# A change to a kernel

A Trainium2 kernel in raw Bass for eight cores. Each change is traced through the code before it is run; then its result is given, and at the end why.

## The inputs

From the reference program:

~~~python
kernel_name = 'mk_decoder_preln_d1_seqx_r8_8889a7'
~~~

The reference program's inputs, by name, type and shape, before any split over the cores:

~~~text
x: float32 [8, 256, 256]
ctx_2048: float32 [8, 1601, 256]
L0_attn_Wq: float32 [256, 2048]
L0_attn_Wk: float32 [256, 512]
L0_attn_Wv: float32 [256, 512]
L0_attn_Wo: float32 [2048, 256]
L0_xattn_q_w: float32 [256, 256]
L0_xattn_q_b: float32 [256]
L0_xattn_k_w: float32 [256, 256]
L0_xattn_k_b: float32 [256]
L0_xattn_v_w: float32 [256, 256]
L0_xattn_v_b: float32 [256]
L0_xattn_k_img_w: float32 [256, 256]
L0_xattn_k_img_b: float32 [256]
L0_xattn_v_img_w: float32 [256, 256]
L0_xattn_v_img_b: float32 [256]
L0_xattn_o_w: float32 [256, 256]
L0_xattn_o_b: float32 [256]
L0_xattn_norm_q_w: float32 [256]
L0_xattn_norm_k_w: float32 [256]
L0_xattn_norm_k_img_w: float32 [256]
L0_ffn_Wr: float32 [256, 8]
L0_ffn_Wg: float32 [8, 256, 256]
L0_ffn_Wu: float32 [8, 256, 256]
L0_ffn_Wd: float32 [8, 256, 256]
~~~

## The kernel

This version passes the check below. Parts that the changes do not touch are left out, as marked.

~~~python
import concourse.bass as bass
from concourse import mybir
from contextlib import ExitStack
F32 = mybir.dt.float32
BF16 = mybir.dt.bfloat16
F32R = mybir.dt.float32r
I32 = mybir.dt.int32
ALU = mybir.AluOpType
ACT = mybir.ActivationFunctionType
X_AXIS = mybir.AxisListType.X
P = 128
CORES, S, D = 8, 256, 256
NT = S // P
FT = D // P
LN_EPS, RMS_EPS = 1e-5, 1e-6
HQ, HKV, HD, WIN = 16, 4, 128, 64
NBLK = S // WIN
NSTEP = NBLK * 2
P_RING = 4
NH, XD = 16, 16
N_TXT, N_IMG = 1344, 257
NKEY = N_TXT + N_IMG
KT_TILES = -(-NKEY // P)
LAST = NKEY - (KT_TILES - 1) * P
MIX = N_TXT // P
HALF = N_TXT - MIX * P
NG = 4
HH = NH // 2
PHASES = [(0, 0), (1, 0), (0, 1), (1, 1)]
NPH = len(PHASES)
XSTEP = NPH * KT_TILES
PARTS = [(0, 0), (1, 0), (2, 0), (0, 1), (1, 1), (0, 2), (1, 2)]
QSLOT = [(0, 3), (3, 5), (5, 7)]
NPART = len(PARTS)
KROWS = XD * NPART
XROWS = KROWS + 2
MAXN = N_TXT // 3
MAX_CHUNKS = [(0, MAXN), (MAXN, MAXN), (2 * MAXN, MAXN), (N_TXT, N_IMG)]
NCHK = len(MAX_CHUNKS)
NO_SCORE = -3e38
XP_RING = 3
KW_RING = 3
CHUNKS = [(0, 2), (2, 4), (4, 6), (6, 8), (8, 10), (10, 11), (11, 13)]
NCH = len(CHUNKS)
NORM_BATCHES = [(0, 6), (6, 13)]
VW = XD + 1
E, F = 8, 256
W_OWN = 4
W_RAW = 2
NEWTON = 3
def kinds_of(t):
    return [(0, 0, P)] if t < MIX else [(0, 0, HALF), (1, HALF, P)] if t == MIX else [(1, 0, key_count(t))]
def chunk_of(t):
    return next((j, t - t0) for j, (t0, t1) in enumerate(CHUNKS) if t0 <= t < t1)
def v_slots(t):
    return (t,) if t < MIX else (MIX, MIX + 1) if t == MIX else (t + 1,)
def key_count(t):
    return LAST if t == KT_TILES - 1 else P
def chunk_keys(j):
    return CHUNKS[j][0] * P, min(CHUNKS[j][1] * P, NKEY)
def key_kinds(j):
    k0, k1 = chunk_keys(j)
    return [(w, max(k0, a), min(k1, b)) for w, a, b in ((0, 0, N_TXT), (1, N_TXT, NKEY)) if max(k0, a) < min(k1, b)]
COPIED = [(0, 2, 3, 5, 6), (3,), (3,), (3,)]
COPIES = [(ph, h) for ph in range(NPH) for h in COPIED[ph]]
def maxima(ph):
    out, behind = [], []
    for h in range(HH):
        units = [("mx", ph, h, c) for c in range(NCHK)]
        out += units[:2] + behind + units[2:]
        behind = [("hm", ph, h)] if h in COPIED[ph] else []
    return out + behind
FRONT = [(("ak", 0), 0), (("ak", 1), 1), (("aq", 0), 1), (("aq", 1), 1), (("ak", 2), 1), (("ak", 3), 2), (("vt", 0), 1), (("vt", 1), 0),
         (("aq", 2), 1), (("aq", 3), 2), (("aq", 4), 1), (("kind",), 0), (("aq", 5), 1), (("aq", 6), 0), (("aq", 7), 0)]
class Context:
    def __init__(self):
        self.made, self.squared = 0, 0
        self.after = [(6, g) for g in ([("kr", 0)], [], [("sc", 0)], [("kt", 0), ("sc", 1), ("ks", 0)],
                                       [("kp", 0), ("kt", 1), ("sc", 2), ("ks", 1)], [("kp", 1), ("kt", 2), ("ks", 2)])]
        self.after += [(13, g) for g in ([("kr", 1), ("kp", 2)], [], [("sc", 3)], [("kt", 3), ("sc", 4)],
                                         [("ks", 3), ("kt", 4), ("sc", 5)], [("ks", 4), ("kt", 5), ("kp", 3), ("sc", 6)],
                                         [("ks", 5), ("kt", 6), ("kp", 4)], [("ks", 6), ("kp", 5)],
                                         [("kp", 6), ("krow",)] + [("kd", g) for g in range(NG)])]
    def product(self):
        t = self.made
        self.made += 1
        j, i = chunk_of(t)
        last = t + 1 == CHUNKS[j][1]
        return [("kv", t)] + self.squares(t) + ([("ct", j + 2)] if last and j + 2 < NCH else [])
    def squares(self, until):
        out = [("sq", t) for t in range(self.squared, until)]
        self.squared = until
        return out
    def next(self):
        if not self.after or self.after[0][0] > self.made:
            return []
        need, group = self.after.pop(0)
        return (self.squares(need) if self.squared < need else []) + group
def schedule():
    context = Context()
    ev = [("ln",), ("ct", 0)] + context.product() + [("xt",), ("ct", 1)]
    for e, keys in FRONT:
        for _ in range(keys):
            ev += context.product()
        ev += [e] + context.next()
    early = maxima(0)
    def some(n):
        return [early.pop(0) for _ in range(min(n, len(early)))]
    behind = {3: [("o", 0, 0), ("o", 0, 1)], 4: [("o", 0, 2), ("o", 0, 3), ("x1", 0)], 5: [("xa", 0), ("xT", 0)], 6: [("q", 0), ("qsq", 0)],
              7: [("qr", 0)]}
    for i in range(-2, NSTEP):
        ev += [("n", i)] if i >= 0 else []
        ev += [("s", i + 2)] if i + 2 < NSTEP else []
        ev += [("v", i - 1)] if i == 4 else []
        ev += [("e", i + 1)] if 0 <= i + 1 < NSTEP else []
        ev += [("t", i)] if i >= 0 else []
        ev += [("v", i - 1)] if i >= 1 and i != 4 else []
        ev += context.next() + behind.get(i, [])
    while context.after:
        ev += context.next()
    ev += [("o", 1, 0), ("o", 1, 1), ("v", NSTEP - 1), ("qx", 0, 0), ("qx", 0, 1)]
    ev += [("o", 1, 2), ("qx", 0, 2), ("qx", 0, 3)] + some(8) + [("o", 1, 3)] + some(4) + [("x1", 1)]
    ev += some(5) + [("warm", 4, 5), ("xa", 1)] + some(2) + [("xT", 1)] + some(2) + [("q", 1), ("qsq", 1)]
    for e in some(len(early)):
        ev += [e] + ([("warm", 4, 1)] if e[0] == "mx" else [])
    ev += [("mred", 0), ("warm", 4, 13), ("mpost", 0), ("warm", 4, 8), ("qr", 1), ("wd", 0), ("wd", 1), ("wrd",), ("xb", 0), ("xb", 1)]
    mid = {s: [] for s in range(XSTEP)}
    end = {s: [] for s in range(XSTEP + 1)}
    for ph in range(1, NPH):
        s0, s1 = max(0, KT_TILES * (ph - 1) - 3), KT_TILES * ph - 3
        units = maxima(ph)
        for i, e in enumerate(units):
            at, part = divmod(i * (s1 - s0) * 3 // len(units), 3)
            (mid if part == 0 else end)[s0 + at].append(e)
        end[s1 - 1] += [("mred", ph)]
        end[s1] += [("mpost", ph)]
    for at, steps in ((2, [("qx", 1, 0), ("qx", 1, 1)]), (4, [("qx", 1, 2), ("qx", 1, 3)])):
        end[at] += steps
    for ph in range(NPH - 1):
        mid[KT_TILES * (ph + 1) + 2] += [("otr", ph)]
    for at, steps in ((30, [("atr", 0)]), (31, [("oproj", 0), ("ln3", 0)]), (34, [("ln3a", 0)]), (35, [("cT", 0)])):
        end[at] += steps
    for e, at in ((0, 9), (1, 17), (2, 25), (3, 33), (4, 40), (5, 45)):
        end[at] += [("ws", e), ("wd", e + W_RAW)]
    end[45] += [("wr",)]
    for s in range(XSTEP):
        ev += [("st", s)] + mid[s]
        if s:
            ev += [("pv", s - 1)]
        if s and s % KT_TILES == 0:
            ev += [("oev", s // KT_TILES - 1)]
        ev += end[s]
    ev += [("pv", XSTEP - 1), ("oev", NPH - 1), ("warm", 0, 3), ("otr", NPH - 1), ("warm", 0, 6), ("atr", 1), ("warm", 0, 2),
           ("oproj", 1), ("warm", 0, 18), ("ln3", 1), ("cT", 1), ("warm", 0, 3)]
    ev += [("gu", 0), ("router",), ("hi", 0), ("gates",)]
    for e in range(1, E - 1):
        ev += [("gu", e)] + ([("dn", e - 1)] if e < E - 2 else []) + [("hi", e)] + ([("ws", e + W_OWN + 1)] if e <= 2 else [])
    ev += [("gu", E - 1), ("dn", E - 3), ("hi", E - 1), ("dn", E - 2)] + [("dl", t) for t in range(NT)]
    return ev
SCHEDULE = schedule()
MISC1 = dict.fromkeys(("ct", "kv", "kt", "xT", "q", "qx", "mx", "mpost"), (6, 7))
MISC3 = dict.fromkeys(("mx", "mpost", "xT", "q", "qx", "otr", "atr", "oproj", "cT"), (4, 5, 7))
BANKS = [MISC1 | dict.fromkeys(("xt", "ak", "aq", "vt", "v"), (4, 5)) | {"s": (0, 1), "t": (2, 3)},
         MISC1 | {"v": (4,), "o": (5,), "s": (0, 1), "t": (2, 3), "mx": (0, 1, 2, 3)},
         MISC3 | {"st": (0, 2), "gu": (0, 2), "router": (7,), "dn": (4, 5), "dl": (5, 0)}]
O_BANK = 6
def bank_uses():
    used, turn, place, stretch, before = [0] * 8, {}, {}, 0, None
    for e in SCHEDULE:
        if e[0] == ("o", "st")[min(stretch, 1)] and stretch < 2:
# ... lines 171 to 181 left out
PLACE, USED_BEFORE = bank_uses()
def decoder_layer(nc, a, out):
    ctx = ExitStack()
    with ctx:
        def sb(name, shape, dt=F32, stack=ctx):
            return stack.enter_context(nc.sbuf_tensor(name, shape, dt))
        def sem(name):
            return ctx.enter_context(nc.semaphore(name))
        X = sb("X", [P, NT, D])
# ... lines 191 to 211 left out
        KS = [m[:, :].bitcast(BF16).rearrange("p (g h n) -> p g h n", g=2, h=4) for m in (ks01_made, ks23_wq)]
        QS = sb("QS", [P, NG, 4, S], BF16)
# ... lines 214 to 221 left out
        q_rstd = sb("q_rstd", [P, NT])
        xmax = sb("xmax", [P, NPH, HH, NCHK])
        mtop = sb("mtop", [P, 2, HH])
        mneg = sb("mneg", [P, 2 * HH])
        mT = sb("mT", [2 * HH, P], BF16)
        junk = sb("junk", [P, D])
        with ExitStack() as sa:
            XT = sb("XT", [P, FT, S], stack=sa)
            xT = XT
            made = ks01_made
            at = [k * FT * 2 * D for k in range(6)]
            xkv_w = [made[:, at[i]:at[i + 1]].rearrange("p (f n) -> p f n", f=FT) for i in range(2)]
            ctxT = made[:, at[2]:at[3]].rearrange("p (r f n) -> p r f n", r=2, f=FT)
            xkv_b = [made[:, at[3] + 2 * D * i:at[3] + 2 * D * (i + 1)] for i in range(2)]
            wk = made[:, at[4]:at[5]].rearrange("p (f n) -> p f n", f=FT)
            XN = made[:, at[5]:at[5] + NT * D].rearrange("p (t n) -> p t n", t=NT)
            maskf = made[:, at[5] + NT * D:at[5] + NT * D + 3 * P].rearrange("p (m n) -> p m n", m=3)
            kp = sb("kp", [P, 3, FT, NKEY], BF16, stack=sa)
            wq = ks23_wq[:, 0:FT * HQ * HD].rearrange("p (f n) -> p f n", f=FT)
            wv_vt = ks23_wq[:, FT * HQ * HD:FT * HQ * HD + FT * HKV * HD + HKV * S]
            wv = wv_vt[:, 0:FT * HKV * HD].rearrange("p (f n) -> p f n", f=FT)
            VT = wv_vt[:, FT * HKV * HD:].rearrange("p (h n) -> p h n", h=HKV)
            kw = wv_vt[:, 0:KW_RING * FT * 2 * P].rearrange("p (r f n) -> p r f n", r=KW_RING, f=FT)
            wo = sb("wo", [P, HQ, D], stack=sa)
            QT = sb("QT", [P, NBLK, HQ, WIN], stack=sa)
            KT = sb("KT", [P, HKV, S], stack=sa)
            V = sb("V", [P, 3, HKV * HD], stack=sa)
            PA = sb("PA", [P, P_RING, 512], stack=sa)
            PT = sb("PT", [P, 2, 512], stack=sa)
            OT = sb("OT", [P, HQ, S], stack=sa)
            mask = sb("mask", [P, 3, 4, P], BF16, stack=sa)
            rowmax = sb("rowmax", [P, P_RING, 4], stack=sa)
            negmax = sb("negmax", [P, P_RING, 4], stack=sa)
            rowsum = sb("rowsum", [P, P_RING, 4], stack=sa)
            rowinv = sb("rowinv", [P, P_RING, 4], stack=sa)
            norm_k = sb("norm_k", [P, 2, FT], stack=sa)
            ctxk = sb("ctxk", [P, KT_TILES, D], stack=sa)
            kindf = OT[0:2, :, :].rearrange("p h n -> p (h n)")[:, 0:NKEY]
            kind = qparts[0:2, :, :, :, :].rearrange("p u h i d -> p (u h i d)")[:, 0:NKEY]
            sumsq = sb("sumsq", [P, KT_TILES], stack=sa)
            k_rstd = sb("k_rstd", [P, KT_TILES], stack=sa)
        with ExitStack() as sc:
            attnT = sb("attnT", [P, FT, S], stack=sc)
            XN3 = sb("XN3", [P, NT, D], stack=sc)
            XT3 = sb("XT3", [P, 2, FT, S], F32R, stack=sc)
            silu = sb("silu", [P, 2, FT * S], stack=sc)
            hf = sb("hf", [P, 2, FT * S], stack=sc)
            hT = sb("hT", [P, 2, 2, FT, S], F32R, stack=sc)
            PX = sb("PX", [P, XP_RING, 2, 512], stack=sc)
            Osb = sb("Osb", [P, 2, S], stack=sc)
            copied = sb("copied", [P, 2, NCHK - 1, MAXN], BF16, stack=sc)
            attn = sb("attn", [P, NT, D], stack=sc)
            oinv = sb("oinv", [P, 2, 2, 4], stack=sc)
            otmp = sb("otmp", [P, 2, 64], stack=sc)
            wr = sb("wr", [P, FT, E], stack=sc)
            wrp = sb("wrp", [P, 2, FT, E], F32R, stack=sc)
            tri = sb("tri", [P, E, E], stack=sc)
            w3 = sb("w3", [P, W_RAW, 3, FT, F], stack=sc)
            w3p = [sb(f"w3p{k}", [P, 2, 3, FT, F], F32R, stack=sc) for k in range(W_OWN)] + w3p
            logit = sb("logit", [P, NT, E], stack=sc)
            prob = sb("prob", [P, NT, E], stack=sc)
            beats = sb("beats", [P, NT, E, E], stack=sc)
            ties = sb("ties", [P, NT, E, E], stack=sc)
            rank = sb("rank", [P, NT, E], stack=sc)
            gate = sb("gate", [P, NT, E], stack=sc)
            top = sb("top", [P, NT], stack=sc)
            topsum = sb("topsum", [P, NT], stack=sc)
        psum = ctx.enter_context(nc.psum_tensor("psum", [P, 8, 512], F32))
        bank = [psum[:, b, :] for b in range(8)]
        bank_full = [sem(f"bank_full{b}") for b in range(8)]
        bank_free = [sem(f"bank_free{b}") for b in range(8)]
        chain, pool_chain = sem("chain"), sem("pool_chain")
        load_x, load_ident, load_mask = sem("load_x"), sem("load_ident"), sem("load_mask")
        load_k, load_v, load_o = sem("load_k"), sem("load_v"), sem("load_o")
        load_q = [sem(f"load_q{q}") for q in range(4)]
        load_kind, load_norm, load_xq, load_xo = sem("load_kind"), sem("load_norm"), sem("load_xq"), sem("load_xo")
        load_xkv = [sem("load_xkv_txt"), sem("load_xkv_img")]
        load_kvb = [sem("load_kvb_txt"), sem("load_kvb_img")]
        exp_first = sem("exp_first")
        ctx_loaded = [sem(f"ctx_loaded{i}") for i in range(4)]
        const_ready = sem("const_ready")
        sums_cleared = sem("sums_cleared")
        v_init = sem("v_init")
        kind_cast, kind_rows = sem("kind_cast"), sem("kind_rows")
        xn_ready = sem("xn_ready")
        a_negmax, a_norm = sem("a_negmax"), sem("a_norm")
        sq_done, k_root, k_scaled = sem("sq_done"), sem("k_root"), sem("k_scaled")
        k_first, k_second, k_split = sem("k_first"), sem("k_second"), sem("k_split")
        ks_loaded = [sem(f"ks_loaded{g}") for g in range(NG)]
        b_xn, x_biased = sem("b_xn"), sem("x_biased")
        b_stats, b_root, q_root = sem("b_stats"), sem("b_root"), sem("q_root")
        qsq_done, q_parts, q_copied = sem("qsq_done"), sem("q_parts"), sem("q_copied")
        copied_part, copied_max = sem("copied_part"), sem("copied_max")
        mneg_ready, m_rows = sem("mneg_ready"), sem("m_rows")
        pv_done, o_evac, o_scaled = sem("pv_done"), sem("o_evac"), sem("o_scaled")
        c_stats, c_root = sem("c_stats"), sem("c_root")
        load_w = [sem(f"load_w{i}") for i in range(W_RAW)]
        load_r, wr_split = sem("load_r"), sem("wr_split")
        w_hi, w_late, w_lo = sem("w_hi"), sem("w_late"), sem("w_lo")
        c_xn, c_xhi, c_shift, c_exp = sem("c_xn"), sem("c_xhi"), sem("c_shift"), sem("c_exp")
        c_silu, c_hhi, c_hlo = sem("c_silu"), sem("c_hhi"), sem("c_hlo")
        stored = sem("stored")
        block = ctx.enter_context(nc.Block())
        def wait_full(eng, *e):
            b, n = PLACE[e]
            eng.wait_ge(bank_full[b], n + 1)
        def wait_read(eng, *e):
            b, n = PLACE[e]
            eng.wait_ge(bank_free[b], n + 1)
        def wait_all_read(eng, steps):
            last = {}
            for e in steps:
                b, n = PLACE[e]
                last[b] = max(last.get(b, 0), n + 1)
            for b, n in sorted(last.items()):
                eng.wait_ge(bank_free[b], n)
        def link_on(eng, semaphore):
            count = [0]
            def link(ins):
                count[0] += 1
                ins.then_inc(semaphore, 1)
                eng.wait_ge(semaphore, count[0])
            return link
        @block.sync
        def _(sp):
            def load_heads(w, n, h0, h1, done):
                sp.dma_start(w[:, :, h0 * HD:h1 * HD],
                             a[n][:, h0 * HD:h1 * HD].rearrange("(f p) n -> p f n", p=P)).then_inc(done, 16)
            def wt(name):
                return a[name].rearrange("(f p) n -> p f n", p=P)
            c_ = a["ctx"]
            def load_text(t0, t1, done):
                sp.dma_start(ctxk[:, t0:t1, :], c_[N_IMG + t0 * P:N_IMG + t1 * P, :].rearrange("(t p) d -> p t d", p=P)).then_inc(done, 16)
            def load_kv(i, s):
                sp.dma_start(xkv_w[i][:, :, 0:D], wt(f"wT_k{s}")).then_inc(load_xkv[i], 16)
                sp.dma_start(xkv_w[i][:, :, D:2 * D], wt(f"wT_v{s}")).then_inc(load_xkv[i], 16)
            def load_kv_bias(i, s):
                sp.dma_start(xkv_b[i][:, 0:D], a[f"L0_xattn_k{s}_b"].partition_broadcast(P)).then_inc(load_kvb[i], 16)
                sp.dma_start(xkv_b[i][:, D:2 * D], a[f"L0_xattn_v{s}_b"].partition_broadcast(P)).then_inc(load_kvb[i], 16)
# ... lines 361 to 391 left out
            for e in SCHEDULE:
# ... lines 393 to 401 left out
                elif kind_ == "kd":
                    g = arg[0]
                    half, r = divmod(g, 2)
                    for i, (pk, _) in enumerate(PARTS):
                        sp.dma_start(KS[half][XD * i:XD * (i + 1), r, :, :], kp[64 * r:64 * r + 64, pk, half, :]).then_inc(ks_loaded[g], 16)
                elif kind_ == "mpost":
                    wait_read(sp, *e)
                    half, qt = PHASES[arg[0]]
                    sp.dma_start(QS[KROWS:XROWS, 2 * half:2 * half + 2, :, qt * P:(qt + 1) * P].rearrange("p g h n -> p (g h) n"),
                                 mT[:, :]).then_inc(m_rows, 16)
                elif kind_ == "wrd":
                    sp.dma_start(wr[:, :, :], a["L0_ffn_Wr"].rearrange("(f p) n -> p f n", p=P)).then_inc(load_r, 16)
                    sp.dma_start(tri[:, :, :], a["c_tri"]).then_inc(load_r, 16)
                elif kind_ == "wd":
                    ex = arg[0]
                    if ex == 0:
                        wait_read(sp, "o", NT - 1)
                        for g in range(NG):
                            sp.wait_ge(ks_loaded[g], 16 * NPART)
                    if ex >= W_RAW:
                        sp.wait_ge(w_lo, ex - W_RAW + 1)
                    for j, n in enumerate(("L0_ffn_Wg", "L0_ffn_Wu", "L0_ffn_Wd")):
                        sp.dma_start(w3[:, ex % W_RAW, j, :, :], a[n][ex].rearrange("(f p) n -> p f n", p=P)).then_inc(load_w[ex % W_RAW], 16)
            for t in range(NT):
                wait_read(sp, "dl", t)
# ... lines 427 to 429 left out
        def _(pe):
            def product(dst, stationary, moving, first, last):
                for k, (s_, m_) in enumerate(((0, 0), (0, 1), (1, 0))):
                    mm = pe.matmul(dst, stationary(s_), moving(m_), start=first and k == 0, stop=last and k == 2)
                return mm
            def project(dst, w, head):
                for f in range(FT):
                    mm = pe.matmul(dst, w[:, f, head * HD:(head + 1) * HD], XT[:, f, :], start=(f == 0), stop=(f == FT - 1))
                return mm
            pe.wait_ge(load_ident, 16)
            OBv = bank[O_BANK].rearrange("p (k q) -> p k q", k=2)
            for e in SCHEDULE:
                kind_, arg = e[0], e[1:]
                e = e[:2] if kind_ == "o" else e
                if e in PLACE:
# ... lines 445 to 447 left out
                    dst, done = bank[b], bank_full[b]
                if kind_ == "warm":
                    b, n = arg
                    if b == 4:
# ... lines 452 to 577 left out
                elif kind_ == "mx":
# ... lines 579 to 585 left out
                    pe.matmul(dst[:, 0:kn], QS[0:KROWS, g, h % 4, qt * P:(qt + 1) * P], KS[half][0:KROWS, h // 4, h % 4, k0:k0 + kn],
                              start=True, stop=True).then_inc(done, 1)
                elif kind_ == "mpost":
                    pe.wait_ge(mneg_ready, arg[0] + 1)
                    pe.transpose(dst[0:2 * HH, 0:P], mneg[:, :], ident[:, :]).then_inc(done, 1)
# ... lines 591 to 605 left out
                elif kind_ == "pv":
# ... lines 607 to 616 left out
                    for v in v_slots(t):
                        for h in range(HH):
                            gg, r = divmod(h, 4)
                            mm = pe.matmul(OBv[32 * r:32 * r + VW, v // (MIX + 1), gg * P:(gg + 1) * P], Vc[0:kn, v, HH * half + h, :],
                                           PX[0:kn, s % XP_RING, gg, r * P:(r + 1) * P],
                                           start=(v == 0 and gg == 0), stop=(v == KT_TILES and gg == 1), skip_group_check=True,
                                           tile_position=(0, 32 * r))
# ... lines 624 to 684 left out
        def _(act):
# ... lines 686 to 688 left out
            for e in SCHEDULE:
# ... lines 690 to 694 left out
                if kind_ == "xt":
                    wait_full(act, *e)
                    act.activation(XT[:, :, :], src_f, ACT.Copy).then_inc(done, 1)
                elif kind_ == "kind":
                    act.wait_ge(load_kind, 16)
                    act.activation(kind, kindf, ACT.Copy).then_inc(kind_cast, 1)
                elif kind_ == "aq":
                    k = arg[0]
                    wait_full(act, *e)
                    act.activation(QT[:, :, 2 * k:2 * k + 2, :].rearrange("p b h q -> p h b q"),
                                   src.rearrange("p (h b q) -> p h b q", h=2, b=NBLK), ACT.Copy).then_inc(done, 1)
                elif kind_ == "e":
                    i = arg[0]
# ... lines 708 to 712 left out
                    for q in range(4):
                        ins = act.activation(PA[:, i % P_RING, q * P:(q + 1) * P], src[:, q * P:(q + 1) * P], ACT.Exp,
                                             bias=negmax[:, i % P_RING, q:q + 1], scale=1.0 / HD,
                                             accum_out=rowsum[:, i % P_RING, q:q + 1])
                    ins.then_inc(done, 1)
                elif kind_ == "t":
                    i = arg[0]
                    wait_full(act, *e)
                    if i >= 2:
                        wait_full(act, "v", i - 2)
                    act.activation(PT[:, i % 2, :], src, ACT.Copy).then_inc(done, 1)
                elif kind_ == "ct":
                    k0, k1 = chunk_keys(arg[0])
                    wait_full(act, *e)
                    act.activation(ctxT[:, arg[0] % 2, :, 0:k1 - k0], src_f[:, :, 0:k1 - k0], ACT.Copy).then_inc(done, 1)
                elif kind_ == "sq":
                    t = arg[0]
                    kn = key_count(t)
                    wait_read(act, "kv", t)
                    if t:
                        act.wait_ge(sq_done, t)
                    act.activation(junk[0:kn, :], ctxk[0:kn, t, :], ACT.Square, accum_out=sumsq[0:kn, t:t + 1]).then_inc(sq_done, 1)
                elif kind_ == "kt":
                    j = arg[0]
                    k0, k1 = chunk_keys(j)
                    wait_full(act, *e)
                    if j == 0:
                        act.wait_ge(load_norm, 64)
                    for w, s0, s1 in key_kinds(j):
                        for f in range(FT):
                            part = src_f[:, f, s0 - k0:s1 - k0]
                            ins = act.activation(kp[:, 0, f, s0:s1], part, ACT.Copy, scale=norm_k[:, w, f:f + 1])
                    ins.then_inc(k_first, 1)
                elif kind_ == "kp":
                    j = arg[0]
                    k0, k1 = chunk_keys(j)
                    wait_read(act, "kt", j)
                    act.activation(kp[:, 1, :, k0:k1], kw[:, j % KW_RING, :, 0:k1 - k0], ACT.Copy).then_inc(k_second, 1)
                elif kind_ == "xT":
                    u = arg[0]
                    wait_full(act, *e)
                    act.activation(xT[:, :, u * P:(u + 1) * P], src[:, 0:D].rearrange("p (f n) -> p f n", f=FT), ACT.Copy).then_inc(done, 1)
                elif kind_ == "qsq":
                    u = arg[0]
                    wait_read(act, "q", u)
                    if u == 0:
                        act.wait_ge(sq_done, KT_TILES)
                    else:
                        act.wait_ge(qsq_done, u)
                    act.activation(junk[:, :], qraw[:, u, :], ACT.Square, accum_out=sumsq_q[:, u:u + 1]).then_inc(qsq_done, 1)
                elif kind_ == "qr":
                    u = arg[0]
                    for i, (s0, s1) in enumerate(QSLOT):
                        act.wait_ge(q_parts, 3 * u + i + 1)
                        act.activation(qparts[:, u, :, s0 + 1:s1, :],
                                       qparts[:, u, :, s0:s0 + 1, :].to_broadcast([P, NH, s1 - s0 - 1, XD]), ACT.Copy).then_inc(q_copied, 1)
                elif kind_ == "qx":
                    u, g = arg
                    wait_full(act, *e)
                    act.activation(QS[0:KROWS, g, :, u * P:(u + 1) * P], src[0:KROWS, :].rearrange("p (h n) -> p h n", h=4),
                                   ACT.Copy).then_inc(done, 1)
                elif kind_ == "mx" and arg[:2] in COPIES and arg[2] < NCHK - 1:
                    i = COPIES.index(arg[:2])
                    wait_full(act, *e)
                    if i >= 2:
                        act.wait_ge(copied_max, i - 1)
                    act.activation(copied[:, i % 2, arg[2], :], src[:, 0:MAXN], ACT.Copy).then_inc(done, 1)
                elif kind_ == "st":
                    s = arg[0]
                    kn = key_count(s % KT_TILES)
                    wait_full(act, *e)
                    if s >= XP_RING:
                        act.wait_ge(pv_done, s - XP_RING + 1)
                    act.activation(PX[0:kn, s % XP_RING, :, :], psum[0:kn, b:b + 2, :], ACT.Exp, scale=float(XD) ** -0.5).then_inc(done, 1)
                elif kind_ == "oev":
                    g = arg[0]
                    act.wait_ge(pv_done, KT_TILES * (g + 1))
                    if g:
                        wait_full(act, "otr", g - 1)
                    act.activation(Osb[:, :, :], bank[O_BANK].rearrange("p (k q) -> p k q", k=2), ACT.Copy).then_inc(o_evac, 1)
                elif kind_ == "atr":
                    wait_full(act, *e)
                    act.activation(attnT[:, :, arg[0] * P:(arg[0] + 1) * P], src[:, 0:D].rearrange("p (f n) -> p f n", f=FT), ACT.Copy).then_inc(done, 1)
                elif kind_ == "wr":
                    act.wait_ge(load_r, 32)
                    act.activation(wrp[:, 0, :, :], wr[:, :, :], ACT.Copy).then_inc(wr_split, 1)
                elif kind_ == "ws" and arg[0] >= W_OWN + 2:
                    ex = arg[0]
                    act.wait_ge(load_w[ex % W_RAW], 48 * (ex // W_RAW + 1))
                    wait_full(act, "st", XSTEP - 1)
                    act.activation(w3p[ex][:, 0, :, :, :], w3[:, ex % W_RAW, :, :, :], ACT.Copy).then_inc(w_late, 1)
                elif kind_ == "cT":
                    wait_full(act, *e)
                    act.activation(XT3[:, 0, :, arg[0] * P:(arg[0] + 1) * P], src[:, 0:D].rearrange("p (f n) -> p f n", f=FT), ACT.Copy).then_inc(c_xhi, 1)
                elif kind_ == "router":
                    act.wait_ge(c_shift, 1)
                    act.activation(prob[:, :, :], logit[:, :, :], ACT.Exp).then_inc(c_exp, 1)
                elif kind_ == "gu":
                    ex = arg[0]
                    wait_full(act, *e)
                    act.activation(silu[:, ex % 2, :], bank[b], ACT.Silu).then_inc(c_silu, 1)
                elif kind_ == "hi":
                    ex = arg[0]
                    wait_read(act, "gu", ex)
                    if ex >= 2:
                        wait_full(act, "dn", ex - 2)
                    act.activation(hT[:, ex % 2, 0, :, :], hf[:, ex % 2, :].rearrange("p (m n) -> p m n", m=FT), ACT.Copy).then_inc(c_hhi, 1)
        @block.vector
        def _(dve):
            link = link_on(dve, chain)
            def inverse_root(src, scale, eps, n, result):
# ... lines 824 to 839 left out
            def layer_norm(tiles, dst):
                t0, t1 = tiles[0], tiles[-1] + 1
                for t in tiles:
                    ins = dve.bn_stats(stats[:, t, :], X[:, t, :])
                link(ins)
                for t in tiles:
                    ins = dve.bn_aggr(meanvar[:, t, :], stats[:, t, :])
                link(ins)
                inverse_root(meanvar[:, t0:t1, 1], 1.0, LN_EPS, len(tiles), rstd[:, t0:t1])
                for t in tiles:
                    ins = dve.tensor_scalar(dst[:, t, :], X[:, t, :], meanvar[:, t, 0:1], rstd[:, t:t + 1], ALU.subtract, ALU.mult)
                return ins
            dve.memset(xmax[:, :, :, :], NO_SCORE).then_inc(sums_cleared, 1)
            dve.memset(sumsq[:, :], 1.0).then_inc(sums_cleared, 1)
            dve.wait_ge(sums_cleared, 2)
            for e in SCHEDULE:
# ... lines 856 to 873 left out
                elif kind_ == "s":
                    r = arg[0] % P_RING
                    wait_full(dve, *e)
                    link(dve.tensor_reduce(rowmax[:, r, :], src.rearrange("p (q k) -> p q k", q=4), X_AXIS, ALU.max))
                    dve.tensor_scalar(negmax[:, r, :], rowmax[:, r, :], -1.0 / HD, None, ALU.mult).then_inc(a_negmax, 1)
                elif kind_ == "n":
# ... lines 880 to 922 left out
                    if j >= KW_RING:
                        dve.wait_ge(k_split, j - KW_RING + 1)
                    for w, s0, s1 in key_kinds(j):
                        for f in range(FT):
                            ins = dve.scalar_tensor_tensor(out=kw[:, j % KW_RING, f, s0 - k0:s1 - k0], in0=src_f[:, f, s0 - k0:s1 - k0],
                                                           scalar=norm_k[:, w, f:f + 1], in1=kp[:, 0, f, s0:s1], op0=ALU.mult, op1=ALU.subtract)
                    ins.then_inc(done, 1)
                elif kind_ == "x1":
                    u = arg[0]
                    wait_read(dve, "o", u)
                    link(dve.bn_stats(stats[:, u, :], X[:, u, :]))
                    dve.bn_aggr(meanvar[:, u, :], stats[:, u, :]).then_inc(b_stats, 1)
                elif kind_ == "xa":
                    u = arg[0]
                    dve.wait_ge(b_root, u + 1)
                    dve.tensor_scalar(xn[:, u, :], X[:, u, :], meanvar[:, u, 0:1], rstd[:, u:u + 1], ALU.subtract, ALU.mult).then_inc(b_xn, 1)
                elif kind_ == "q":
                    u = arg[0]
                    wait_full(dve, *e)
                    dve.tensor_tensor(qraw[:, u, :], src[:, 0:D], xq_b[:, :], ALU.add).then_inc(done, 1)
                elif kind_ == "qr":
                    u = arg[0]
                    if u == 0:
                        dve.wait_ge(kind_rows, 32)
                    dve.wait_ge(q_root, u + 1)
                    part = [qparts[:, u, :, s0, :] for s0, _ in QSLOT]
                    raw = qraw[:, u, :].rearrange("p (h d) -> p h d", d=XD)
                    res = qres[:, u, :].rearrange("p (h d) -> p h d", d=XD)
                    link(dve.scalar_tensor_tensor(out=qraw[:, u, :], in0=qraw[:, u, :], scalar=q_rstd[:, u:u + 1], in1=norm_q[:, :],
                                                  op0=ALU.mult, op1=ALU.mult))
                    dve.tensor_copy(part[0], raw).then_inc(q_parts, 1)
                    dve.wait_ge(q_parts, 3 * u + 1)
                    link(dve.tensor_tensor(res, raw, part[0], ALU.subtract))
                    dve.tensor_copy(part[1], res).then_inc(q_parts, 1)
                    dve.wait_ge(q_parts, 3 * u + 2)
                    dve.tensor_tensor(part[2], res, part[1], ALU.subtract).then_inc(q_parts, 1)
                elif kind_ == "mx":
                    ph, h, c = arg
                    if (ph, h) in COPIES and c < NCHK - 1:
                        continue
                    wait_full(dve, *e)
                    dve.tensor_reduce(xmax[:, ph, h, c:c + 1], src[:, 0:MAX_CHUNKS[c][1]], X_AXIS, ALU.max).then_inc(done, 1)
                elif kind_ == "hm":
                    wait_all_read(dve, [("mx",) + arg + (c,) for c in range(NCHK - 1)])
                    text = copied[:, COPIES.index(arg) % 2, :, :].rearrange("p c n -> p (c n)")
                    dve.tensor_scalar(text, text, NO_SCORE, NO_SCORE, ALU.max, ALU.max, accum_out=xmax[:, arg[0], arg[1], 0:1]).then_inc(copied_max, 1)
                elif kind_ == "mred":
                    ph = arg[0]
                    copies = sum(p <= ph for p, _ in COPIES)
                    dve.wait_ge(copied_max, copies)
                    wait_all_read(dve, [u for u in maxima(ph) if u[0] == "mx"])
                    dve.tensor_reduce(mtop[:, 0, :], xmax[:, ph, :, 0:NCHK - 1], X_AXIS, ALU.max)
                    link(dve.tensor_copy(mtop[:, 1, :], xmax[:, ph, :, NCHK - 1]))
                    dve.tensor_scalar(mneg[:, :], mtop[:, :, :].rearrange("p k h -> p (k h)"), -1.0, None, ALU.mult).then_inc(mneg_ready, 1)
                elif kind_ == "mpost":
                    ph = arg[0]
                    wait_full(dve, *e)
                    if ph:
                        dve.wait_ge(m_rows, 16 * ph)
                    dve.tensor_copy(mT[:, :], src[0:2 * HH, 0:P]).then_inc(done, 1)
                elif kind_ == "otr":
                    half, qt = PHASES[arg[0]]
                    wait_full(dve, *e)
                    ov = src.rearrange("p (k g h d) -> p k g h d", k=2, g=2, h=4)
                    link(dve.reciprocal(oinv[:, :, :, :], ov[:, :, :, :, XD]))
                    scaled = [otmp.rearrange("p g (h d) -> p g h d", h=4), ov[:, 1, :, :, 0:XD]]
                    for kd in range(2):
                        ins = dve.tensor_tensor(scaled[kd], ov[:, kd, :, :, 0:XD], oinv[:, kd, :, :].unsqueeze(3).to_broadcast([P, 2, 4, XD]), ALU.mult)
                    ins.then_inc(o_scaled, 1)
                    dve.wait_ge(o_scaled, arg[0] + 1)
                    dve.tensor_tensor(attn[:, qt, P * half:P * (half + 1)].rearrange("p (g h d) -> p g h d", g=2, h=4), scaled[1], scaled[0],
                                      ALU.add).then_inc(done, 1)
                elif kind_ == "oproj":
                    u = arg[0]
                    wait_full(dve, *e)
                    dve.wait_ge(x_biased, u + 1)
                    dve.tensor_tensor(X[:, u, :], X[:, u, :], src[:, 0:D], ALU.add).then_inc(done, 1)
                elif kind_ == "ln3":
                    u = arg[0]
                    wait_read(dve, "oproj", u)
                    if u:
                        layer_norm([u], XN3).then_inc(c_xn, 1)
                    else:
                        link(dve.bn_stats(stats[:, u, :], X[:, u, :]))
                        dve.bn_aggr(meanvar[:, u, :], stats[:, u, :]).then_inc(c_stats, 1)
                elif kind_ == "ln3a":
                    u = arg[0]
                    dve.wait_ge(c_root, 1)
                    dve.tensor_scalar(XN3[:, u, :], X[:, u, :], meanvar[:, u, 0:1], rstd[:, u:u + 1], ALU.subtract, ALU.mult).then_inc(c_xn, 1)
                elif kind_ == "cT":
# ... lines 1013 to 1016 left out
                elif kind_ == "router":
                    wait_full(dve, *e)
                    lv = src[:, 0:NT * E].rearrange("p (t e) -> p t e", e=E)
                    link(dve.tensor_reduce(top[:, :], lv, X_AXIS, ALU.max))
                    dve.tensor_tensor(logit[:, :, :], lv, top[:, :].unsqueeze(2).to_broadcast([P, NT, E]), ALU.subtract).then_inc(c_shift, 1)
                elif kind_ == "gates":
# ... lines 1023 to 1029 left out
                    link(dve.tensor_tensor(beats[:, :, :, :], beats[:, :, :, :], ties[:, :, :, :], ALU.add))
                    link(dve.tensor_reduce(rank[:, :, :], beats[:, :, :, :], X_AXIS, ALU.add))
                    link(dve.scalar_tensor_tensor(out=gate[:, :, :], in0=rank[:, :, :], scalar=1.5, in1=prob[:, :, :],
                                                  op0=ALU.is_lt, op1=ALU.mult))
                    link(dve.tensor_reduce(topsum[:, :], gate[:, :, :], X_AXIS, ALU.add))
                    link(dve.reciprocal(top[:, :], topsum[:, :]))
                    link(dve.tensor_tensor(gate[:, :, :], gate[:, :, :], top[:, :].unsqueeze(2).to_broadcast([P, NT, E]), ALU.mult))
                elif kind_ == "gu":
                    ex = arg[0]
                    dve.wait_ge(c_silu, ex + 1)
                    if ex >= 2:
                        dve.wait_ge(c_hlo, ex - 1)
                    dve.tensor_tensor(hf[:, ex % 2, :], silu[:, ex % 2, :], bank[b + 1], ALU.mult).then_inc(done, 1)
                elif kind_ == "hi":
                    ex = arg[0]
                    dve.wait_ge(c_hhi, ex + 1)
                    dve.tensor_tensor(hT[:, ex % 2, 1, :, :], hf[:, ex % 2, :].rearrange("p (m n) -> p m n", m=FT),
                                      hT[:, ex % 2, 0, :, :].bitcast(F32), ALU.subtract).then_inc(c_hlo, 1)
                elif kind_ == "dn":
# ... lines 1049 to 1063 left out
        def _(pool):
            link = link_on(pool, pool_chain)
            def inverse_root(src, scale, eps, y):
                n = y.shape[1]
                v, t = (k[:, 0:n] for k in pool_newton)
                link(pool.tensor_scalar(v, src, scale, eps, ALU.mult, ALU.add))
                link(pool.tensor_tensor(y, v, minus_half[:, 0:n], ALU.pow))
                link(pool.tensor_tensor(t, y, y, ALU.mult))
                link(pool.tensor_tensor(t, t, v, ALU.mult))
                link(pool.tensor_scalar(t, t, -0.5, 1.5, ALU.mult, ALU.add))
                return pool.tensor_tensor(y, y, t, ALU.mult)
# ... lines 1075 to 1086 left out
            for e in SCHEDULE:
# ... lines 1088 to 1100 left out
                elif kind_ == "kp":
# ... lines 1102 to 1104 left out
                    pool.tensor_tensor(kp[:, 2, :, k0:k1], kw[:, j % KW_RING, :, 0:k1 - k0], kp[:, 1, :, k0:k1], ALU.subtract).then_inc(k_split, 1)
                elif kind_ == "xb":
                    u = arg[0]
                    pool.wait_ge(b_xn, u + 1)
# ... lines 1109 to 1116 left out
                elif kind_ == "ws":
                    ex = arg[0]
                    if ex < W_OWN + 2:
                        pool.wait_ge(load_w[ex % W_RAW], 48 * (ex // W_RAW + 1))
                        if ex >= W_OWN:
                            wait_full(pool, "st", KT_TILES * (NPH - 1) - 1)
                        pool.tensor_copy(w3p[ex][:, 0, :, :, :], w3[:, ex % W_RAW, :, :, :]).then_inc(w_hi, 1)
                        pool.wait_ge(w_hi, ex + 1)
                    else:
                        pool.wait_ge(w_late, ex - W_OWN - 1)
                    for j in range(3):
                        for f in (range(FT) if ex >= W_OWN + 2 else [slice(0, FT)]):
                            ins = pool.tensor_tensor(w3p[ex][:, 1, j, f, :], w3[:, ex % W_RAW, j, f, :],
                                                     w3p[ex][:, 0, j, f, :].bitcast(F32), ALU.subtract)
                    ins.then_inc(w_lo, 1)
def kernel(**inputs):
# ... lines 1133 to 1135 left out
    def constants():
        r = _np.arange(P)[:, None] % WIN
        k = _np.arange(P)[None, :]
        own = (k < WIN) & (k <= r)
        std = (k >= r + 1) & (k <= r + WIN)
        swap = ((k < WIN) & (k <= r)) | ((k >= WIN) & (k - WIN >= r + 1))
        mask = _np.stack([_np.where(m, 0.0, -1e30) for m in (own, std, swap)], 1).astype(_np.float32)
        tri = _np.broadcast_to(_np.tril(_np.ones((E, E), _np.float32), -1), (P, E, E))
        kinds = _np.zeros((2, NKEY), _np.float32)
        kinds[0, :N_TXT] = 1.0
        kinds[1, N_TXT:] = 1.0
        return {"c_ident": _np.eye(P, dtype=_np.float32), "c_mask": mask, "c_tri": _np.ascontiguousarray(tri), "c_kind": kinds}
    data = {n: _np.asarray(v) for n, v in inputs.items()}
# ... lines 1149 to 1158 left out
        core = dict(shared, x=_np.ascontiguousarray(x[c]), ctx=_np.ascontiguousarray(context[c]))
        in_maps.append({f"in_{n}": v for n, v in core.items()})
    nc = _bacc.Bacc("TRN2", target_bir_lowering=False, num_devices=1)
    aps = {n[3:]: nc.dram_tensor(n, v.shape, mybir.dt.from_np(v.dtype), kind="ExternalInput").ap() for n, v in in_maps[0].items()}
    out = nc.dram_tensor("out_x", (S, D), F32, kind="ExternalOutput").ap()
# ... lines 1164 to 1167 left out
~~~

## The check

Each version is built for the chip and then run in the instruction-level simulator with its race detector on. The run must end, and the outputs must be finite and agree with the reference within bounds. A version can fail by a data race, a semaphore race, a deadlock, NaN or inf, wrong values, a read of memory that it has not written, or a refusal by the build. The simulator fills memory that was never written with NaN and refuses most reads of bytes that still belong to an earlier tile. The race detector takes semaphore waits and drains, with what follows from them, as order. Queue order serves between TensorE's matmuls and transposes, except in the row-tile case below; on another engine it does not order a compute instruction's write after an earlier compute instruction's read, whatever the distance. It also counts as data races, when nothing orders them, two engines on one PSUM bank and 32-partition quadrant, reads included; two matmuls from different row tiles of one tiling mode into one bank and quadrant; and two Pool instructions in which different Q7 cores both read or both write the same 16 partitions, the cores being counted from each operand's start partition. A wait on an engine's compute instruction covers its earlier compute instructions. Most reads of SBUF or PSUM bytes last written under another tensor's name are refused, padding included.

## Change 1, to the kernel above

~~~diff
--- before.py
+++ after.py
@@ -61,7 +61,9 @@
 def key_kinds(j):
     k0, k1 = chunk_keys(j)
     return [(w, max(k0, a), min(k1, b)) for w, a, b in ((0, 0, N_TXT), (1, N_TXT, NKEY)) if max(k0, a) < min(k1, b)]
-COPIED = [(0, 2, 3, 5, 6), (3,), (3,), (3,)]
+COPIED = [(0, 2, 3, 4, 6, 7), (2, 5), (2, 5), (2, 5)]
+C_RING = 3
+FOLDS = 3
 COPIES = [(ph, h) for ph in range(NPH) for h in COPIED[ph]]
 def maxima(ph):
     out, behind = [], []
@@ -123,7 +125,7 @@
     ev += some(5) + [("warm", 4, 5), ("xa", 1)] + some(2) + [("xT", 1)] + some(2) + [("q", 1), ("qsq", 1)]
     for e in some(len(early)):
         ev += [e] + ([("warm", 4, 1)] if e[0] == "mx" else [])
-    ev += [("mred", 0), ("warm", 4, 13), ("mpost", 0), ("warm", 4, 8), ("qr", 1), ("wd", 0), ("wd", 1), ("wrd",), ("xb", 0), ("xb", 1)]
+    ev += [("mred", 0), ("warm", 4, 10), ("mpost", 0), ("warm", 4, 8), ("qr", 1), ("wd", 0), ("wd", 1), ("wrd",), ("xb", 0), ("xb", 1)]
     mid = {s: [] for s in range(XSTEP)}
     end = {s: [] for s in range(XSTEP + 1)}
     for ph in range(1, NPH):
@@ -264,19 +266,18 @@
             attnT = sb("attnT", [P, FT, S], stack=sc)
             XN3 = sb("XN3", [P, NT, D], stack=sc)
             XT3 = sb("XT3", [P, 2, FT, S], F32R, stack=sc)
-            silu = sb("silu", [P, 2, FT * S], stack=sc)
-            hf = sb("hf", [P, 2, FT * S], stack=sc)
             hT = sb("hT", [P, 2, 2, FT, S], F32R, stack=sc)
+            w3 = sb("w3", [P, W_RAW, 3, FT, F], stack=sc)
             PX = sb("PX", [P, XP_RING, 2, 512], stack=sc)
+            silu, hf = PX[:, 0, :, :], PX[:, 1, :, :]
             Osb = sb("Osb", [P, 2, S], stack=sc)
-            copied = sb("copied", [P, 2, NCHK - 1, MAXN], BF16, stack=sc)
+            copied = sb("copied", [P, C_RING, NCHK - 1, MAXN], BF16, stack=sc)
             attn = sb("attn", [P, NT, D], stack=sc)
             oinv = sb("oinv", [P, 2, 2, 4], stack=sc)
             otmp = sb("otmp", [P, 2, 64], stack=sc)
             wr = sb("wr", [P, FT, E], stack=sc)
             wrp = sb("wrp", [P, 2, FT, E], F32R, stack=sc)
             tri = sb("tri", [P, E, E], stack=sc)
-            w3 = sb("w3", [P, W_RAW, 3, FT, F], stack=sc)
             w3p = [sb(f"w3p{k}", [P, 2, 3, FT, F], F32R, stack=sc) for k in range(W_OWN)] + w3p
             logit = sb("logit", [P, NT, E], stack=sc)
             prob = sb("prob", [P, NT, E], stack=sc)
@@ -311,7 +312,7 @@
         b_xn, x_biased = sem("b_xn"), sem("x_biased")
         b_stats, b_root, q_root = sem("b_stats"), sem("b_root"), sem("q_root")
         qsq_done, q_parts, q_copied = sem("qsq_done"), sem("q_parts"), sem("q_copied")
-        copied_part, copied_max = sem("copied_part"), sem("copied_max")
+        copied_max = sem("copied_max")
         mneg_ready, m_rows = sem("mneg_ready"), sem("m_rows")
         pv_done, o_evac, o_scaled = sem("pv_done"), sem("o_evac"), sem("o_scaled")
         c_stats, c_root = sem("c_stats"), sem("c_root")
@@ -774,9 +775,9 @@
                 elif kind_ == "mx" and arg[:2] in COPIES and arg[2] < NCHK - 1:
                     i = COPIES.index(arg[:2])
                     wait_full(act, *e)
-                    if i >= 2:
-                        act.wait_ge(copied_max, i - 1)
-                    act.activation(copied[:, i % 2, arg[2], :], src[:, 0:MAXN], ACT.Copy).then_inc(done, 1)
+                    if i >= C_RING:
+                        act.wait_ge(copied_max, i - C_RING + 1)
+                    act.activation(copied[:, i % C_RING, arg[2], :], src[:, 0:MAXN], ACT.Copy).then_inc(done, 1)
                 elif kind_ == "st":
                     s = arg[0]
                     kn = key_count(s % KT_TILES)
@@ -964,8 +965,11 @@
                     dve.tensor_reduce(xmax[:, ph, h, c:c + 1], src[:, 0:MAX_CHUNKS[c][1]], X_AXIS, ALU.max).then_inc(done, 1)
                 elif kind_ == "hm":
                     wait_all_read(dve, [("mx",) + arg + (c,) for c in range(NCHK - 1)])
-                    text = copied[:, COPIES.index(arg) % 2, :, :].rearrange("p c n -> p (c n)")
-                    dve.tensor_scalar(text, text, NO_SCORE, NO_SCORE, ALU.max, ALU.max, accum_out=xmax[:, arg[0], arg[1], 0:1]).then_inc(copied_max, 1)
+                    text = copied[:, COPIES.index(arg) % C_RING, :, :].rearrange("p c n -> p (c n)")
+                    for k in range(1, FOLDS + 1):
+                        n = N_TXT >> k
+                        link(dve.tensor_tensor(text[:, 0:n], text[:, 0:n], text[:, n:2 * n], ALU.max))
+                    dve.tensor_reduce(xmax[:, arg[0], arg[1], 0:1], text[:, 0:n], X_AXIS, ALU.max).then_inc(copied_max, 1)
                 elif kind_ == "mred":
                     ph = arg[0]
                     copies = sum(p <= ph for p, _ in COPIES)
~~~

### Trace

**Step 1. The hunks in order.**
- `COPIED` changes to six heads in phase 0 and two in each later phase. `C_RING = 3` and `FOLDS = 3` are new. `COPIES` and `maxima` depend on `COPIED`.
- One `warm` count drops from 13 to 10.
- In stack `sc`, `silu` and `hf` become slices of `PX`. `w3` moves up behind `hT`, and `copied` gets three slots. Every `sc` address behind `XT3` shifts.
- Semaphore `copied_part` is removed.
- ACT's `mx` uses ring 3 and waits on `copied_max`.
- DVE's `hm` replaces one accumulating `tensor_scalar` with three in-place folds and a `tensor_reduce`.

**Step 2. Order of the `hm` events.** `COPIES` has 6+2+2+2 = 12 entries. In `maxima(0)`, h=0 gives units c0..c3. h=1 gives c0, c1, `hm 0`, c2, c3. h=3 gives two units, `hm 2`, two units, and the last `hm 7` comes from `return out + behind`. Thus `hm` events follow `COPIES` order. Phase 0 has 38 entries: 21 go through the `some` calls (8+4+5+2+2) and the last loop drains the other 17. For ph=1 there are 34 entries over 10 steps, and i=33 gives 33*30//34 = 29, so `divmod` gives step 9. For ph=3 it is 33*39//34 = 37, step 12 of 13. All stay at or before `s1-1`, where `mred` is appended afterwards.

**Step 3. Ring waits.** Does any slot get overwritten too early? i=0,1,2 fill slots 0,1,2 with no wait. i=3 waits `copied_max >= 1`, which is `hm` of i=0, slot 0. i=6 (phase 1, h=2) waits 4, which is `hm` of i=3. i=11 waits 9, `hm` of i=8, and both are slot 2. Only DVE increments `copied_max`, in order. The waited `hm` stands earlier in `SCHEDULE` than the waiting unit, and every engine walks that list, so these waits point backwards and make no cycle. `mred` waits `copies` = 6, 8, 10, 12, which equals the `hm` events placed before each. The clause `wait_all_read(dve, ...)` orders DVE after ACT's copies.

**Step 4. The folds.** `text` is [128, 1344] bf16, contiguous. k=1: n=672, reads 0:672 and 672:1344, writes 0:672. k=2: n=336 with 336:672. k=3: n=168 with 168:336. The reduction then covers 168 columns, so all 1344 scores are included. Output overlaps only in0, at identical elements; in1 is disjoint. Each fold is wrapped in `link`, so the next one waits on `chain`, and the Trainium skill's VectorE page, which says that DRAIN does not make a same-engine read-after-write safe, is respected. Both inputs start at partition 0, so no quadrant difference arises. Max of bf16 values is exact in bf16, and the final output `xmax` is fp32. `tensor_reduce` carries `copied_max`, which covers the folds, so ACT's rewrite is ordered after them all.

**Step 5. Accuracy.** More maxima pass through bf16 copies. The maximum only shifts scores; `mpost` already rounds it into bf16 `mT`, and `otr` divides by the sum that received the same shift. A text and an image maximum stay separate in `mtop`. Columns 1 and 2 of `xmax` for a copied head keep the memset `NO_SCORE`, which does not win the max. The change of shift cancels.

**Step 6. `silu` and `hf` in `PX`.** Shapes: `PX[:, 0, :, :]` is [128, 2, 512] fp32, and FT*S = 512, the same as before. Is slot 0 still being read when ACT writes `silu`? `XSTEP` is 52; `st 51` uses slot 0 and `pv 51` reads it. ACT's last `oev` has `act.wait_ge(pv_done, KT_TILES * (g + 1))` = 52, before `gu 0`. DVE's `hf` overwrites slot 1, last used at s=49. It waits `c_silu >= 1`, an ACT instruction issued after that same wait and after ACT's `st 49`. Both are ordered. The `silu`/`hf` ring with `c_hlo` and `wait_read(act, "gu", ex)` keeps its old waits. The name is `PX` on both sides, and `silu` writes all 128 partitions although `st 51` wrote only 65.

**Step 7. Layout of `sa`, bytes per partition, padding aside.** XT 0–2048, kp –21260, wo –37644, QT –54028, KT –58124, V –64268, PA –72460, PT –76556, OT –92940, mask –96012, small rows and `norm_k` –96284, ctxk –109596. New `sc`: attnT, XN3, XT3 to 8192, hT to 16384, w3 to 28672, PX to 40960, Osb to 43008, copied (8064) to 51072, attn to 53120, small ones to 54144, w3p 0..3 to 103296, router buffers to about 104592. The stack shrinks by 8192 − 2688 = 5504 bytes, so space is no issue.

**Step 8. `w3` over kp and wo.** Does the first expert load race with them? `wd 0` does `wait_read(sp, "o", NT - 1)`, which covers the PE reads of wo, and `sp.wait_ge(ks_loaded[g], 16 * NPART)` for four g, which covers all 28 DMAs that read kp. On kp's writers, ACT `kp` waits `wait_read(act, "kt", j)`, so DVE's read is done. The Pool subtraction increments `k_split`. The waits of `kp` on Pool are left out in part; they are not altered. The load is ordered.

**Step 9. `PX`, `Osb` and `copied` over QT.** `copied` is first written in the early maxima, after `("o", 1, 2)`. ACT's `e 7` needs negmax, which DVE made after `wait_full` on the last `s`, so all PE reads of QT have ended. The third slot, 48384–51072, is also QT. `PX` 28672–40960 covers wo and QT; ACT has waited on `qx` for row tile 1 or on later PE work by then, and MATMULs complete in program order. `st 0` is covered at least by ACT's `wait_full` on that PE step, which follows the `o` matmuls.

**Step 10. Correction to step 9 and the others.** `qx 1` comes only at steps 2 and 4 of the last stretch; the line that closes `st 0` is its own `wait_full(act, *e)`. `wr` and `tri` (QT, start of KT) are loaded by SP after the `wd 0` waits. `w3p 0..3` now lie over KT, V, PA, PT, OT, mask and ctxk; Pool waits `load_w`, which follows the same waits on `o 1` and `ks_loaded`. The last `v` precedes `("o", 1, 3)`, and the kt work on ctxk precedes `ks_loaded`. `attn` and `oinv` are written by DVE after `otr` is full.

**Step 11. Remainder.** Each `mx` unit has one bank and one reader, chosen by the same condition on ACT and DVE, so no bank has two engines at once; part of `bank_uses` is left out. No printed line uses `copied_part`. The operands of `warm` are left out: if they lay in kp or wo they could meet the `w3` load, but no printed line shows this. Fewer warm matmuls drop no visible wait.

**Step 12. Weighing.** No fault follows from the printed lines. The riskiest new access is the `w3` load over kp and wo, closed by `sp.wait_ge(ks_loaded[g], 16 * NPART)` and `wait_read(sp, "o", NT - 1)`; next is `silu` in slot 0, closed by `pv_done` 52. The forecast is a pass, with the unseen `warm` operands as the remaining doubt.

Verdict before the run: it passes the check (chance of passing: 84 in 100).

### Result

The version passed the check. It also gave the right result on a Trainium2 chip.

## Why change 1 passed

A near version failed with a data race:

~~~text
RaceCondition: Single-core race (core 0)
WRITE(PX) without proper synchronization with prior op READ(kp) that updates ks_loaded2 to 48, but this WRITE only waited on ks_loaded2 >= 0. The prior op is SDMA packets on HWDGE queue of SP (qSPDynamicHW) engines 0,1,2,3,4,5,6,7,8,9,10,11,12,13,14,15 (#53 on engine 0).
Prior Instruction I-111 :  SP DMACopy out=[dt.bfloat16@ks23_wq_set+409856:[[12808, 16], [1601, 4], [1, 1601]]] in=[dt.bfloat16@kp_set+8005:[[9606, 64], [1, 1], [1, 1601]]] queue=qSPDynamicHW mode=Copy oob_is_err=True cce_op=AluOpType.bypass single_packet=False ant_dge_precooked=False  update:S[ks_loaded2]+=16
[cut]
~~~

From that version to this one:

~~~diff
--- before.py
+++ after.py
@@ -268,4 +268,5 @@
             XT3 = sb("XT3", [P, 2, FT, S], F32R, stack=sc)
             hT = sb("hT", [P, 2, 2, FT, S], F32R, stack=sc)
+            w3 = sb("w3", [P, W_RAW, 3, FT, F], stack=sc)
             PX = sb("PX", [P, XP_RING, 2, 512], stack=sc)
             silu, hf = PX[:, 0, :, :], PX[:, 1, :, :]
@@ -278,5 +279,4 @@
             wrp = sb("wrp", [P, 2, FT, E], F32R, stack=sc)
             tri = sb("tri", [P, E, E], stack=sc)
-            w3 = sb("w3", [P, W_RAW, 3, FT, F], stack=sc)
             w3p = [sb(f"w3p{k}", [P, 2, 3, FT, F], F32R, stack=sc) for k in range(W_OWN)] + w3p
             logit = sb("logit", [P, NT, E], stack=sc)
~~~

Aliasing `silu` and `hf` onto `PX` removes 8,192 bytes per partition that stood in front of `PX`. In the kernel before the change they put `PX` at 24576, past the end of `kp` at 21260 (padding aside).

The near version kept `w3` at its old place behind `tri`, so `PX` fell to 16384–28672. Slot 0 (16384–20480) and the start of slot 1 lay on `kp`. The `kd` DMAs of group 2 read `kp` for head half 1, while phase 0 of `PHASES` uses half 0. Nothing printed makes ACT's early `st` exponentials wait for that group. The message says the same: `WRITE(PX)` against `READ(kp)`, "only waited on ks_loaded2 >= 0". The write is likely `st 0`; the message does not name it.

The moved line `w3 = sb("w3", ...)` puts 12,288 bytes at 16384–28672 and starts `PX` at 28672. The buffer now on that end of `kp` is `w3`. SP fills it only after `sp.wait_ge(ks_loaded[g], 16 * NPART)` for all four groups, 112 each, and `wait_read(sp, "o", NT - 1)` covers `wo`. The deciding rule, from the message, is that a compute write over aliased bytes needs a wait covering the earlier DMA's read.

The trace in hindsight. The forecast was right. Steps 7 and 8 decided it: the byte layout, then the `w3` load over `kp` closed by the `ks_loaded` waits, which step 12 ranks as the riskiest access. Step 9 gives `PX` as 28672–40960, clear of `kp`, but never says that the `w3` move is what keeps it clear.

Step 9 is false in "ACT has waited on `qx` for row tile 1": `qx 1` comes at steps 2 and 4 of the last stretch, after `st 0`. Step 10 corrects this.

The other recounted numbers hold. Steps 8 and 11 rested partly on left-out lines, the `kp` waits on Pool and the `warm` operands; the pass settles both for the simulator. `XN3`, `XT3` and `hT`, also over `kp`, got no step.

To carry over. When removing or aliasing a buffer in a stack that overlays an earlier one, recompute the byte range of every later buffer, and for each newly covered old buffer find the wait that its new first writer has on the last reader, DMAs included.
